# A change to a kernel

A Trainium2 kernel in raw Bass. Each change is traced through the code before it is run; then its result is given, and at the end why.

## The inputs

From the reference program:

~~~python
kernel_name = 'mk_conv_preact_d2_conv_nhwc256_r4_dc814e'
~~~

The reference program's inputs, by name, type and shape:

~~~text
x: float32 [32, 32, 32, 64]
L0_conv_q: float32 [2, 16]
L0_conv_Wk: float32 [64, 32]
L0_conv_Wv: float32 [64, 32]
L0_conv_Wmlp: float32 [32, 4]
L0_conv_alpha: float32 []
L0_conv_We: float32 [4, 3, 3, 64, 64]
L0_conv_be: float32 [4, 64]
L1_conv_t_in_w: float32 [256, 64]
L1_conv_t_conv_w: float32 [128, 4]
L1_conv_t_conv_b: float32 [128]
L1_conv_t_xproj_w: float32 [36, 128]
L1_conv_t_dt_w: float32 [128, 4]
L1_conv_t_dt_b: float32 [128]
L1_conv_t_A_log: float32 [128, 16]
L1_conv_t_D: float32 [128]
L1_conv_t_out_w: float32 [64, 128]
L1_conv_d_in_w: float32 [256, 64]
L1_conv_d_conv_w: float32 [128, 4]
L1_conv_d_conv_b: float32 [128]
L1_conv_d_xproj_w: float32 [36, 128]
L1_conv_d_dt_w: float32 [128, 4]
L1_conv_d_dt_b: float32 [128]
L1_conv_d_A_log: float32 [128, 16]
L1_conv_d_D: float32 [128]
L1_conv_d_out_w: float32 [64, 128]
~~~

## The kernel

This version passes the check below. Parts that the changes do not touch are left out, as marked.

~~~python
from contextlib import ExitStack
import concourse.bass as bass
from concourse import mybir
IMAGES, SIDE, CH = 32, 32, 64
HEADS, DIM_HEAD, EXPERTS, STEPS = 2, 16, 4, 3
PIX = SIDE * SIDE // 2
ROWS2 = SIDE // 2
INNER, STATES, TAPS = 128, 16, 4
SEQS = PIX // SIDE
UNITS = IMAGES * 4
MAIN, ANTI = 3 * 128, 3 * 64
PHASES = 2 * STEPS
PAD = TAPS - 1
WIDE = SIDE + PAD
def build(nc, x_in, wk, q, wvT, wmlp, alpha, we, be, mamba_w, out, mid_x, mid_n):
    f32, bf16 = mybir.dt.float32, mybir.dt.bfloat16
    ACT, ALU = mybir.ActivationFunctionType, mybir.AluOpType
    X = mybir.AxisListType.X
    ctx = ExitStack()
    def sb(name, shape, dt=f32):
        return ctx.enter_context(nc.sbuf_tensor(name, shape, dt))
    def sem(name):
        return ctx.enter_context(nc.semaphore(name))
    with ctx:
# ... lines 25 to 62 left out
            soft=sb("soft", [128, PIX]), relu=sb("relu", [128, PIX]),
# ... lines 64 to 79 left out
        dve_chain = sem("dve_chain")
        def anti_of(rows, half, e):
            return we_sb[rows, e, MAIN:].rearrange("p (d c) -> p d c", d=3)[:, :, 64 * half:64 * half + 64]
        first_loads = [(wk_sb[:], wk), (q_sb[:], q.partition_broadcast(128)), (wv_sb[:], wvT), (wmlp_sb[:], wmlp),
# ... lines 84 to 97 left out
        FIRST, EXPERT, MAMBA = 16 * len(first_loads), 16 * len(expert_loads), 16 * len(mamba_loads)
        norm_rows = nc.dram_tensor("norm_rows", (IMAGES, 128, ROWS2 * WIDE), f32, kind="Internal").ap()
# ... lines 100 to 110 left out
        def load_mamba(sp):
            for dst, src in mamba_loads:
                sp.dma_start(dst, src).then_inc(mamba_loaded, 16)
        def tap_diags(m):
            for k in range(TAPS):
                dg = nc.vector.tensor_scalar(tap_diag[m][:, k, :], ident[:], wc[m][:, k:k + 1], None, ALU.mult)
            dg.then_inc(diag_ready, 1)
# ... lines 118 to 144 left out
        def prepare_tensor(pe, part):
            if part < 2:
                pe.wait_ge(diag_ready, part + 1)
                nc.tensor.matmul(p_conv[2 + part][:], ones[:], tap_diag[part][:].rearrange("p k e -> p (k e)"),
                                 start=True, stop=True).then_inc(taps_spread, 1)
            else:
                pe.wait_ge(mamba_loaded, MAMBA)
                pe.wait_ge(route_ready, 1)
                for m in range(2):
                    nc.tensor.matmul(p_conv[m][:, 0:128], wdt_in[m][:], wdt_out[m][:],
                                     start=True, stop=True).then_inc(wdt_products, 1)
        def prepare_scalar(act):
            act.wait_ge(mamba_loaded, MAMBA)
            for m in range(2):
                nc.scalar.activation(wa[m][:], wa[m][:], ACT.Exp).then_inc(a_exp, 1)
# ... lines 160 to 176 left out
            def place(ap, fill, base, pattern, count):
                nc.gpsimd.affine_select(out=ap, in_=ap, compare_op=ALU.not_equal, fill=fill, base=base,
                                        pattern=pattern, channel_multiplier=1).then_inc(const_built, 1)
                pool.wait_ge(const_built, count)
# ... lines 181 to 287 left out
def stage1(nc, ctx, memory, x_in, mid_x, norm_rows, c):
    f32 = mybir.dt.float32
    ACT, ALU = mybir.ActivationFunctionType, mybir.AluOpType
    X = mybir.AxisListType.X
    TEAM = 4
    BODIES = IMAGES // (2 * TEAM)
    R = TEAM * 4 * HEADS * 2
    ZEROS, ZEROS_DVE = 2 * TEAM * 3, 2 * TEAM * 2 + 2
    def sb(name, shape, dt=f32):
        return memory.enter_context(nc.sbuf_tensor(name, shape, dt))
    def sem(name):
        return ctx.enter_context(nc.semaphore(name))
# ... lines 300 to 317 left out
    map_scratch = nc.dram_tensor("map_scratch", (2 * TEAM, PIX), f32, kind="Internal").ap()
# ... lines 319 to 341 left out
    p_route = memory.enter_context(nc.psum_tensor("p_route", [128, 512], f32))
    p_conv = [memory.enter_context(nc.psum_tensor(f"p_conv{a}", [128, 512], f32)) for a in team]
    p_modul = memory.enter_context(nc.psum_tensor("p_modul", [128, 512], f32))
    p_small = memory.enter_context(nc.psum_tensor("p_small", [128, 512], f32))
    p_gn = memory.enter_context(nc.psum_tensor("p_gn", [128, 512], f32))
    P_SWAP, P_SUM, P_LOGIT = slice(0, 1), slice(8, 10), slice(16, 16 + TEAM * EXPERTS)
    P_MEAN, P_VAR = slice(0, TEAM), slice(16, 16 + TEAM)
# ... lines 349 to 390 left out
    def ge(eng, s, value):
        if value > 0:
            eng.wait_ge(s, value)
    def each_phase(eng, slot):
        for i in range(BODIES):
            for k in range(PHASES):
                slot(i, k, i > 0 or k == PHASES - 1, i < BODIES - 1 or k < PHASES - 1)
    def norm_in_phase(i, k, before, after):
        if k == PHASES - 1:
            return (4 * i + 2, "in", 0) if after else None
        if k == 0:
            return (4 * i - 1 if before else 1, "in", 1)
        if k in (1, 2) and before:
            return (4 * i - 1 + k, "out", k - 1)
        return None
    def conv_taken(eng, i, k, a):
        if k < PHASES - 2:
            ge(eng, x_step, 16 * i + (4 * k + a + 1))
        else:
            ge(eng, x1_ready, 8 * i + (4 * (k - PHASES + 2) + a + 1))
    def fetch_fresh(sp, body, g):
        for a in team:
            sp.dma_start(fresh[g][a][:], x_in[2 * TEAM * body + TEAM * g + a]).then_inc(fresh_in[g], 16)
    def fetch_first(sp):
        for g in two:
            fetch_fresh(sp, 0, g)
    def store_x(sp, g, body=BODIES - 1):
        sp.wait_ge(x1_ready, 8 * body + 4 * g + 4)
        for a in team:
            sp.dma_start(mid_x[2 * TEAM * body + TEAM * g + a], x1[g][a][:]).then_inc(stored[g], 16)
    def store_norm(sp, g, body=BODIES - 1):
        sp.wait_ge(x_out, 2 * body + g + 1)
        for a in team:
            sp.dma_start(norm_rows[2 * TEAM * body + TEAM * g + a],
                         xn[g][a][:].rearrange("p j w -> p (j w)")).then_inc(stored[g], 16)
    def sync_program(sp):
        def fetch(body, g):
            for a in team:
                sp.dma_start(x1[g][a][:], x_in[2 * TEAM * body + TEAM * g + a]).then_inc(x_loaded[g], 16)
        def spread_map(P):
            sp.wait_ge(map_ready, P + 1)
            sp.dma_start(map_scratch[:], map_rows[:]).then_inc(map_stored, 16)
            ge(sp, padded_ready, 4 * P)
            sp.wait_ge(map_stored, 16 * P + 16)
            for h in two:
                rows = map_scratch[TEAM * h:TEAM * h + TEAM].rearrange("a n -> (a n)")
                sp.dma_start(map_all[CH * h:CH * h + CH, :, :].rearrange("p a n -> p (a n)"),
                             rows.partition_broadcast(CH)).then_inc(map_loaded, 16)
        def slot(i, k, before, after):
            spread_map(i * PHASES + k)
            if k in (0, 1) and after and i < BODIES - 1:
                sp.wait_ge(x_norm, 2 * i + k + 1)
                fetch_fresh(sp, i + 1, k)
            if k in (2, 3) and i:
                store_x(sp, k - 2, i - 1)
                store_norm(sp, k - 2, i - 1)
                sp.wait_ge(stored[k - 2], 32 * TEAM * i)
                fetch(i, k - 2)
# ... lines 449 to 451 left out
    def group_mean(pe, n):
        pe.wait_ge(gn_mean_in, n + 1)
        nc.tensor.matmul(p_gn[:, P_MEAN], c["group_mean"][:], moments[:, :, 0],
                         start=True, stop=True).then_inc(gn_mean, 1)
    def group_var(pe, n):
        pe.wait_ge(gn_var_in, n + 1)
        nc.tensor.matmul(p_gn[:, P_VAR], c["group_mean"][:], gn[:, 2, :],
                         start=True, stop=True).then_inc(gn_var, 1)
    def conv_main(pe, i, k, a):
        g, P = k % 2, i * PHASES + k
        bank = p_conv[a]
# ... lines 463 to 473 left out
    def conv_anti(pe, i, k, a):
        g, P = k % 2, i * PHASES + k
        bank = p_conv[a]
        pe.wait_ge(shifted_ready, 4 * P + a + 1)
        for dx in range(3):
            mm = nc.tensor.matmul(bank[:], w_mixed[g][a][:, 1, dx, :], shifted[g][a][:, :, dx:dx + SIDE],
                                  start=False, stop=(dx == 2))
        mm.then_inc(conv_done, 1)
    def last_conv(pe, a):
        conv_main(pe, BODIES - 1, PHASES - 1, a)
        if a == 2:
            group_mean(pe, 4 * BODIES - 2)
        conv_anti(pe, BODIES - 1, PHASES - 1, a)
        if a == 2:
            group_var(pe, 4 * BODIES - 2)
    def last_norm(pe):
        group_mean(pe, 4 * BODIES - 1)
        group_var(pe, 4 * BODIES - 1)
    def tensor_program(pe, prepare):
        def score(i, k, a):
            g, t = k % 2, k // 2
            P = i * PHASES + k
            if a == 0:
                ge(pe, parts_ready, P)
            if t == 0:
                pe.wait_ge(x_norm, 2 * i + g + 1)
            else:
                pe.wait_ge(x_step, 16 * i + (4 * (k - 2) + a + 1))
            mm = nc.tensor.matmul(p_route[:], route[:, 128 * a:128 * a + 128], xc[g][a][:], start=(a == 0), stop=(a == TEAM - 1))
            if a == TEAM - 1:
                mm.then_inc(score_done, 1)
        def swap(P):
            pe.wait_ge(top_ready, P + 1)
            nc.tensor.matmul(p_small[:, P_SWAP], c["neg_swap"][:], top[:], start=True, stop=True).then_inc(swap_done, 1)
        def total(P):
            pe.wait_ge(parts_ready, P + 1)
            nc.tensor.matmul(p_small[:, P_SUM], c["both_par"][:], parts[:], start=True, stop=True).then_inc(sum_done, 1)
        def logits(P):
            pe.wait_ge(ratios_ready, P + 1)
            nc.tensor.matmul(p_small[:, P_LOGIT], c["ones"][0:R, :], ratios[:], start=True, stop=True).then_inc(logit_done, 1)
        def modulation(P):
            pe.wait_ge(mod_w_ready, P + 1)
            ge(pe, map_ready, P)
            nc.tensor.matmul(p_modul[:], mod_w[:], attn[:], start=True, stop=True).then_inc(modul_done, 1)
        def slot(i, k, before, after):
            norm = norm_in_phase(i, k, before, after)
            P = i * PHASES + k
            last = (i, k - 1) if k else (i - 1, PHASES - 1)
            runs_conv = k > 0 or before
            if runs_conv:
                conv_main(pe, *last, 0)
            score(i, k, TEAM - 1)
            if runs_conv:
                conv_anti(pe, *last, 0)
            swap(P)
            if norm:
                group_mean(pe, norm[0])
            if runs_conv:
                conv_main(pe, *last, 1)
            else:
                prepare(pe, 0)
            total(P)
            if norm:
                group_var(pe, norm[0])
            if runs_conv:
                conv_anti(pe, *last, 1)
            else:
                prepare(pe, 1)
            logits(P)
            modulation(P)
            if runs_conv:
                for a in (2, 3):
                    conv_main(pe, *last, a)
                    conv_anti(pe, *last, a)
            else:
                prepare(pe, 2)
            if after:
                for a in range(TEAM - 1):
                    score(*((i, k + 1) if k < PHASES - 1 else (i + 1, 0)), a)
# ... lines 553 to 562 left out
    def group_root(act, n):
        act.wait_ge(gn_v, n + 1)
        nc.scalar.activation(gn[:, 4, :], gn[:, 3, :], ACT.Ln).then_inc(gn_ln, 1)
        act.wait_ge(gn_ln, n + 1)
        nc.scalar.activation(gn[:, 5, :], gn[:, 4, :], ACT.Exp, scale=-0.5).then_inc(gn_rs, 1)
    def norm_apply(act, n, kind, pair):
        act.wait_ge(gn_scale, n + 1)
        for a in team:
            src, dst = ((fresh[pair][a][:], xc[pair][a][:]) if kind == "in" else
                        (x1[pair][a][:].rearrange("p (j w) -> p j w", w=SIDE), xn[pair][a][:, :, PAD:]))
            o = nc.scalar.activation(dst, src, ACT.Identity, scale=gn[:, 9, a:a + 1], bias=gn[:, 7, a:a + 1])
        o.then_inc(x_norm if kind == "in" else x_out, 1)
    def shift(act, P, g, a):
        ge(act, conv_done, 4 * (P - 2) + a + 1)
        act.wait_ge(padded_ready, 4 * P + a + 1)
        nc.scalar.copy(shifted[g][a][0:64, 0:ROWS2 - 1, :], padded[g][a][0:64, 1:, :])
        nc.scalar.copy(shifted[g][a][64:128, 1:ROWS2, :],
                       padded[g][a][64:128, :ROWS2 - 1, :]).then_inc(shifted_ready, 1)
    def last_shifts(act):
        for a in (2, 3):
            shift(act, BODIES * PHASES - 1, 1, a)
    def last_root(act, g):
        group_root(act, 4 * BODIES - 2 + g)
    def last_apply(act, g):
        norm_apply(act, 4 * BODIES - 2 + g, "out", g)
    def scalar_program(act, prepare):
        def step_out(i, k, a):
            g = k % 2
            act.wait_ge(conv_done, 4 * (i * PHASES + k) + a + 1)
            nc.scalar.activation(xc[g][a][:], p_conv[a][:], ACT.Identity,
                                 bias=bias[g][:, a:a + 1]).then_inc(x_step, 1)
        def scale_experts(P, a):
            ge(act, w_ready, 4 * P + a - 1)
            b = a % 2
            nc.scalar.mul(mix0[b][:], c["we"][:, 0, :], wsel[:, a, 0:1]).then_inc(scaled, 1)
        def slot(i, k, before, after):
            P, g = i * PHASES + k, k % 2
            norm = norm_in_phase(i, k, before, after)
            steps = 1 <= k <= PHASES - 2
            act.wait_ge(neg_top_ready, P + 1)
            ge(act, modul_done, P)
            nc.scalar.activation(attn[:], p_route[0:R, :], ACT.Exp, bias=neg_top[:],
                                 accum_out=parts[0:R, 1:2]).then_inc(exp_done, 1)
            if steps:
                step_out(i, k - 1, 0)
            if norm:
                group_root(act, norm[0])
            act.wait_ge(wexp_in, P + 1)
            nc.scalar.activation(prob[:], logit[:], ACT.Exp, scale=1.0 / 1.5).then_inc(wexp_done, 1)
            if steps:
                step_out(i, k - 1, 1)
            act.wait_ge(modul_done, P + 1)
            ge(act, map_stored, 16 * P)
            nc.scalar.activation(map_rows[:], p_modul[0:2 * TEAM, :], ACT.Identity, bias=1.0).then_inc(map_ready, 1)
            if P == 0:
                prepare(act)
                act.wait_ge(*c["experts_loaded"])
            act.wait_ge(wsel_ready, P + 1)
            scale_experts(P, 0)
            scale_experts(P, 1)
            if norm:
                norm_apply(act, *norm)
            if steps:
                step_out(i, k - 1, 2)
            scale_experts(P, 2)
            scale_experts(P, 3)
            if steps:
                step_out(i, k - 1, 3)
            shift(act, P, g, 0)
            shift(act, P, g, 1)
            if after:
                shift(act, P, g, 2)
                shift(act, P, g, 3)
# ... lines 636 to 639 left out
    def gpsimd_program(pool):
        for g in two:
            for a in team:
                nc.gpsimd.memset(padded[g][a][:, :, 0:1], 0.0).then_inc(zeroed, 1)
                nc.gpsimd.memset(padded[g][a][:, :, SIDE + 1:], 0.0).then_inc(zeroed, 1)
                nc.gpsimd.memset(xn[g][a][:, :, 0:PAD], 0.0).then_inc(zeroed, 1)
        def slot(i, k, before, after):
            P, g = i * PHASES + k, k % 2
            pool.wait_ge(map_loaded, 32 * P + 32)
            for a in team:
                ge(pool, conv_done, 4 * (P - 2) + a + 1)
                nc.gpsimd.tensor_tensor(padded[g][a][:, :, 1:SIDE + 1],
                                        map_all[:, a, :].rearrange("p (j w) -> p j w", j=ROWS2),
                                        xc[g][a][:].rearrange("p (j w) -> p j w", j=ROWS2),
                                        ALU.mult).then_inc(padded_ready, 1)
        each_phase(pool, slot)
    n_links = [0]
    def chain(dve, ins):
        n_links[0] += 1
        ins.then_inc(link, 1)
        dve.wait_ge(link, n_links[0])
    def norm_moments(dve, src):
        for a in team:
            st = nc.vector.bn_stats(stats[:, a, :], src[a][:])
        chain(dve, st)
        nc.vector.memset(hold[:], 0.0)
        for a in team:
            ag = nc.vector.bn_aggr(moments[:, a, :], stats[:, a, :])
        ag.then_inc(gn_mean_in, 1)
    def norm_variance_in(dve, n, free=None):
        dve.wait_ge(gn_mean, n + 1)
        if free:
            ge(dve, *free)
        chain(dve, nc.vector.tensor_copy(gn[:, 0, :], p_gn[:, P_MEAN]))
        chain(dve, nc.vector.tensor_tensor(gn[:, 1, :], moments[:, :, 0], gn[:, 0, :], ALU.subtract))
        chain(dve, nc.vector.tensor_tensor(gn[:, 2, :], gn[:, 1, :], gn[:, 1, :], ALU.mult))
        nc.vector.tensor_tensor(gn[:, 2, :], gn[:, 2, :], moments[:, :, 1], ALU.add).then_inc(gn_var_in, 1)
    def norm_variance(dve, n):
        dve.wait_ge(gn_var, n + 1)
        nc.vector.tensor_scalar(gn[:, 3, :], p_gn[:, P_VAR], 1e-5, None, ALU.add).then_inc(gn_v, 1)
    def norm_scale(dve, n):
        dve.wait_ge(gn_rs, n + 1)
        for src_r, dst_r in ((5, 8), (8, 9)):
            chain(dve, nc.vector.tensor_tensor(gn[:, 6, :], gn[:, src_r, :], gn[:, src_r, :], ALU.mult))
            chain(dve, nc.vector.tensor_tensor(gn[:, 6, :], gn[:, 6, :], gn[:, 3, :], ALU.mult))
            chain(dve, nc.vector.tensor_scalar(gn[:, 6, :], gn[:, 6, :], -0.5, 1.5, ALU.mult, ALU.add))
            chain(dve, nc.vector.tensor_tensor(gn[:, dst_r, :], gn[:, 6, :], gn[:, src_r, :], ALU.mult))
        nc.vector.scalar_tensor_tensor(gn[:, 7, :], gn[:, 0, :], -1.0, gn[:, 9, :],
                                       ALU.mult, ALU.mult).then_inc(gn_scale, 1)
    def step_last(dve, i, g, some):
        k = 2 * (STEPS - 1) + g
        dve.wait_ge(x_loaded[g], 16 * TEAM * i + 16 * TEAM)
        for a in some:
            dve.wait_ge(conv_done, 4 * (i * PHASES + k) + a + 1)
            nc.vector.scalar_tensor_tensor(x1[g][a][:], p_conv[a][:], bias[g][:, a:a + 1], x1[g][a][:],
                                           ALU.add, ALU.add).then_inc(x1_ready, 1)
    def x1_complete(dve, i, g):
        dve.wait_ge(x1_ready, 8 * i + 4 * g + 4)
    def mix_first(dve, P, g, a):
        dve.wait_ge(scaled, 4 * P + a + 1)
        nc.vector.scalar_tensor_tensor(mix0[a % 2][:], c["we"][:, 1, :], wsel[:, a, 1:2], mix0[a % 2][:],
                                       ALU.mult, ALU.add).then_inc(mix_ready, 1)
    def mix_second(dve, P, g, a):
        dve.wait_ge(mix_ready, 8 * P + (1, 2, 5, 6)[a])
        nc.vector.scalar_tensor_tensor(mix0[a % 2][:], c["we"][:, 2, :], wsel[:, a, 2:3], mix0[a % 2][:],
                                       ALU.mult, ALU.add).then_inc(mix_ready, 1)
    def mix_last(dve, P, g, a):
        dve.wait_ge(mix_ready, 8 * P + (3, 4, 7, 8)[a])
        ge(dve, conv_done, 4 * (P - 2) + a + 1)
        nc.vector.scalar_tensor_tensor(w_mixed[g][a][:].rearrange("p m d c -> p (m d c)"), c["we"][:, 3, :],
                                       wsel[:, a, 3:4], mix0[a % 2][:], ALU.mult, ALU.add).then_inc(w_ready, 1)
    def norm_first(dve):
        nc.vector.memset(top[64:128, :], 0.0).then_inc(zeroed_dve, 1)
        nc.vector.memset(parts[64:128, :], 0.0).then_inc(zeroed_dve, 1)
        dve.wait_ge(fresh_in[0], 16 * TEAM)
        norm_moments(dve, fresh[0])
        norm_variance_in(dve, 0)
        norm_variance(dve, 0)
        norm_scale(dve, 0)
        for g in two:
            for a in team:
                nc.vector.memset(shifted[g][a][0:64, ROWS2 - 1, :], 0.0).then_inc(zeroed_dve, 1)
                nc.vector.memset(shifted[g][a][64:128, 0, :], 0.0).then_inc(zeroed_dve, 1)
# ... lines 723 to 738 left out
    def vector_program(dve, prepare):
        def slot(i, k, before, after):
            g, t = k % 2, k // 2
            P = i * PHASES + k
            runs_conv = k > 0 or before
            def late(stage, *images):
                if runs_conv:
                    for a in images:
                        stage(dve, P - 1, 1 - g, a)
            norm = norm_in_phase(i, k, before, after)
            if norm:
                number, kind, pair = norm
# ... lines 751 to 753 left out
            if k == PHASES - 1:
                ending = (i, 0)
            elif k == 0 and before:
                ending = (i - 1, 1)
            else:
# ... lines 759 to 806 left out
            def per_image(j):
                return col[:, j, :].unsqueeze(2).broadcast_to([128, TEAM, EXPERTS])
            nc.vector.tensor_tensor(logit[:], logit[:], per_image(0), ALU.subtract).then_inc(wexp_in, 1)
            dve.wait_ge(wexp_done, P + 1)
# ... lines 811 to 849 left out
        step_last(dve, BODIES - 1, 1, (0, 1))
    return dict(
        fetch_first=fetch_first, store_x=store_x, store_norm=store_norm, sync=sync_program,
        tensor=tensor_program, last_conv=last_conv, last_norm=last_norm,
# ... lines 854 to 858 left out
def stage2(nc, ctx, memory, mid_x, norm_rows, out, c, early, s1):
    f32, bf16 = mybir.dt.float32, mybir.dt.bfloat16
    ACT, ALU = mybir.ActivationFunctionType, mybir.AluOpType
    ident, wi_rows, wi_cols, w_rows, w_cols, d_diag, wcb, wbc, wdt, wdtb, wa, wo = (
        c[k] for k in ("ident", "wi_rows", "wi_cols", "w_rows", "w_cols", "d_diag", "wcb", "wbc", "wdt", "wdtb", "wa", "wo"))
    N = STATES
    HALF = SIDE // 2
    ROWS, COLS = 0, 1
    BODIES = IMAGES - 2
    DEEP = 8
    LAG = 5
    AHEAD = 4
    CHUNK = 2
    CHUNKS = N // CHUNK
    PAIRS = N // 2
    BY_POOL = (0, 8)
    BY_DVE = tuple(p for p in range(PAIRS) if 2 * p not in BY_POOL)
    POOL_LEAD = 6
    MOVE_LEAD = 2
    AT = dict(project_out=7, leave=8, hold_rows=1,
              project_in=9, project_z=10, silus=11, project_bc=12, project_dt=12, copy_rows=13, soft=13,
              sum_dt=0, copy_dt=1, dtx=5, copy_dtx=15)
    def sb(name, shape, dt=f32):
        return memory.enter_context(nc.sbuf_tensor(name, shape, dt))
    def ps(name):
        return memory.enter_context(nc.psum_tensor(name, [128, 512], f32))
    def sem(name):
        return ctx.enter_context(nc.semaphore(name))
    two, four = range(2), range(4)
    norm_in, xconv, soft, relu, dt, dtx, bc_rows = (
        early[k] for k in ("norm_in", "xconv", "soft", "relu", "dt", "dtx", "bc_rows"))
    bc_all = [sb(f"bc_all{k}", [128, CHUNK, 2, PIX]) for k in range(CHUNKS - 1)]
    pool_drive = [sb(f"pool_drive{b}", [128, 2, PIX]) for b in two]
    decays = sb("decays", [128, DEEP, PIX])
    state = sb("state", [128, DEEP, PIX])
    read = sb("read", [128, DEEP, PIX])
    bc_all.append(sb(f"bc_all{CHUNKS - 1}", [128, CHUNK, 2, PIX]))
    gate = early["gate"] + [sb(f"gate{n}", [128, PIX]) for n in (2, 3)]
    rows_out = sb("rows_out", [128, SIDE, ROWS2])
    gated = [sb(f"gated{b}", [128, PIX]) for b in two]
# ... lines 899 to 901 left out
    bc_scratch = [nc.dram_tensor(f"bc_scratch{b}", (STATES, 2, PIX), f32, kind="Internal").ap() for b in two]
    p_a = ps("p_a")
    p_drive = memory.enter_context(nc.psum_tensor("p_drive", [128, 4, 512], f32))
# ... lines 905 to 907 left out
    STORED = 16 * IMAGES
    norm_loaded = [sem(f"norm_loaded{h}") for h in two]
    resid_loaded = sem("resid_loaded")
    out_stored = sem("out_stored")
# ... lines 912 to 936 left out
    proj_done = sem("proj_done")
    left = sem("left")
    cols_ready = sem("cols_ready")
    decay_zeroed = sem("decay_zeroed")
    def ge(eng, s, value):
        if value > 0:
            eng.wait_ge(s, value)
    def gate_of(unit):
        m, half, image = unit
        if m == ROWS:
            return half + 2 * image if image < 2 else half + 2
        return half + 2 * (image - IMAGES + 2) if image >= IMAGES - 2 else half
    def each_unit(eng, slot):
        first = [(ROWS, v % 2, v // 2) for v in range(4)]
        last = [(COLS, v % 2, IMAGES - 2 + v // 2) for v in range(4)]
        def around(i):
            return [(ROWS, 1, i + 1), (COLS, 0, i), (COLS, 1, i), (ROWS, 0, i + 2), (ROWS, 1, i + 2),
                    (COLS, 0, i + 1), (COLS, 1, i + 1)]
        opening = first + [(COLS, 0, 0), (COLS, 1, 0)]
        for v in range(4):
            slot(v, v % 2, opening[v - 1] if v else None, *opening[v:v + 3])
        for i in range(BODIES):
            units = around(i)
            for v in range(4):
                slot(4 * i + 4 + v, v % 2, *units[v:v + 4])
        for v in range(4):
            slot(UNITS - 4 + v, v % 2, last[v - 1] if v else (ROWS, 1, IMAGES - 1),
                 *(last + [None, None])[v:v + 3])
    def store_rows(sp, u):
        b = u % 2
        sp.wait_ge(rows_copied, u + 1)
        for j in two:
            sp.dma_start(bc_scratch[b][:, j, :], bc_rows[b][STATES * j:STATES * j + STATES, :]).then_inc(rows_stored, 16)
        sp.wait_ge(rows_stored, 32 * u + 32)
    def spread_chunk(sp, u, k):
        ge(sp, read_done, PAIRS * u + k + 1 - PAIRS)
        part = bc_scratch[u % 2][CHUNK * k:CHUNK * k + CHUNK].rearrange("s j n -> (s j n)")
        sp.dma_start(bc_all[k][:].rearrange("p s j n -> p (s j n)"),
                     part.partition_broadcast(128)).then_inc(bc_loaded[k], 16)
    def spread_first(sp):
        store_rows(sp, 0)
        sp.wait_ge(s1["x_norm"], 8)
        sp.wait_ge(s1["conv_done"], 92)
        sp.wait_ge(s1["w_ready"], 96)
        for k in range(CHUNKS - 1):
            spread_chunk(sp, 0, k)
    def spread_rest(sp):
        sp.wait_ge(s1["stored"][0], STORED)
        spread_chunk(sp, 0, CHUNKS - 1)
    def fetch_norm(sp, image, before):
        for h in two:
            ge(sp, z_done, before + h)
            rows = norm_rows[image, CH * h:CH * h + CH, :]
            sp.dma_start(norm_in[h][0:CH, :], rows).then_inc(norm_loaded[h], 16)
            sp.dma_start(norm_in[h][CH:128, 1:], rows[:, 0:SEQS * WIDE - 1]).then_inc(norm_loaded[h], 16)
    def fetch_first(sp):
        fetch_norm(sp, 0, -1)
    def fetch_second(sp):
        fetch_norm(sp, 1, 1)
    def sync_program(sp):
        def store(image):
            sp.wait_ge(left, 4 * image + 6 if image < IMAGES - 1 else UNITS)
            sp.dma_start(out[image], result[:].rearrange("p j w -> p (j w)")).then_inc(out_stored, 16)
        def fetch_resid(image):
            sp.wait_ge(out_stored, 16 * image)
            sp.dma_start(resid[:], mid_x[image]).then_inc(resid_loaded, 16)
        for u in range(1, UNITS):
            store_rows(sp, u)
            for k in range(CHUNKS):
# ... lines 1006 to 1012 left out
                fetch_norm(sp, 2, 3)
            elif u % 4 == 3:
                store(image)
                if image + 3 < IMAGES:
                    fetch_norm(sp, image + 3, u)
            elif u % 4 == 0 and u > 4:
                fetch_resid(image + 1)
        fetch_resid(IMAGES - 1)
        store(IMAGES - 1)
        sp.wait_ge(out_stored, 16 * IMAGES)
    def rows_of(half):
        return norm_in[half][:].rearrange("p (q t) -> p q t", t=WIDE)
    def project_conv(pe, u, unit):
        m, half, image = unit
        if m == ROWS:
            pe.wait_ge(norm_loaded[half], 32 * image + 32)
        else:
            pe.wait_ge(cols_ready, image + 1)
        ge(pe, left, u - 2)
        ge(pe, rows_copied, u)
        if m == ROWS:
            for pair in two:
                mm = nc.tensor.matmul(p_a[:], w_rows[:, pair, :],
                                      rows_of(half)[:, :, PAD - 2 * pair:PAD - 2 * pair + SIDE],
                                      start=(pair == 0), stop=(pair == 1))
        else:
            for p, terms in ((0, ((0, 0), (1, 1), (2, 2))), (1, ((3, 0), (4, 1)))):
                for n, shift in terms:
                    mm = nc.tensor.matmul(p_a[:, 256 * p:256 * p + 256], w_cols[:, n, :],
                                          cols_in[:, HALF * half:HALF * half + HALF, 2 - shift:2 - shift + ROWS2],
                                          start=(shift == 0), stop=((n, shift) == terms[-1]))
        mm.then_inc(conv_done, 1)
    def project_z(pe, u, unit):
        m, half, _ = unit
        ge(pe, dt_ready, u)
        if m == ROWS:
            nc.tensor.matmul(p_b[:], wi_rows[0:CH, INNER:], rows_of(half)[0:CH, :, PAD:],
                             start=True, stop=True).then_inc(z_done, 1)
        else:
            for p in two:
                mm = nc.tensor.matmul(p_b[:, 256 * p:256 * p + 256], wi_cols[p][:, INNER:],
                                      cols_in[:, HALF * half:HALF * half + HALF, 2:], start=True, stop=True)
            mm.then_inc(z_done, 1)
    def project_bc(pe, u, b, unit):
        m = unit[0]
        pe.wait_ge(xconv_ready, u + 1)
        nc.tensor.matmul(p_a[0:2 * N, :], wbc[m][:], xconv[b][:],
                         start=True, stop=True).then_inc(bc_done, 1)
    def project_dt(pe, u, b, unit):
        m = unit[0]
        pe.wait_ge(xconv_ready, u + 1)
        pe.wait_ge(gate_ready, u + 1)
        nc.tensor.matmul(p_b[:], wdt[m][:], xconv[b][:], start=True, stop=True).then_inc(dtraw_done, 1)
    def sum_dt(pe, u):
        pe.wait_ge(relu_done, u + 1)
        nc.tensor.matmul(p_b[:], ident[:], relu[:], start=True, stop=False)
        pe.wait_ge(soft_steps, 3 * u + 3)
        nc.tensor.matmul(p_b[:], ident[:], soft[:], start=False, stop=True).then_inc(dt_summed, 1)
    def project_in(pe, h):
        if h == 0:
            pe.wait_ge(c["mamba_ready"], 1)
            pe.wait_ge(s1["exp_done"], 24)
            pe.wait_ge(s1["parts_ready"], 24)
            pe.wait_ge(s1["map_ready"], 24)
        project_conv(pe, h, (ROWS, h, 0))
        project_z(pe, h, (ROWS, h, 0))
    def project_rest(pe, h):
        project_bc(pe, h, h, (ROWS, h, 0))
        project_dt(pe, h, h, (ROWS, h, 0))
    def tensor_program(pe):
        def add_skip(u, b, unit):
            ge(pe, gated_done, u)
            nc.tensor.matmul(p_y[:], d_diag[unit[0]][:], xconv[b][:], start=True, stop=False).then_inc(skip_added, 1)
        def add_state(u, b, s):
            pe.wait_ge(read_done, PAIRS * u + s // 2 + 1)
            nc.tensor.matmul(p_y[:], ident[:], read[:, s % DEEP, :], start=False, stop=(s == N - 1)).then_inc(y_added, 1)
        def project_out(u, b, unit, rows_used):
            m, half, _ = unit
            pe.wait_ge(rows_copied, rows_used)
            pe.wait_ge(gated_done, u + 1)
            if m == ROWS:
                mm = nc.tensor.matmul(p_a[CH * half:CH * half + CH, :], wo[0][:], gated[b][:],
                                      start=True, stop=True)
            else:
                pe.wait_ge(resid_loaded, 16 * unit[2] + 16)
                nc.tensor.matmul(p_a[:, 0:256], ident[:],
                                 resid[:].rearrange("p (j w) -> p w j", w=SIDE)[:, HALF * half:HALF * half + HALF, :],
                                 start=True, stop=False)
                by_parity = gated[b][:].rearrange("p (n r) -> p n r", r=2)
                for p in two:
                    mm = nc.tensor.matmul(p_a[CH * p:CH * p + CH, 0:256], wo[1][:], by_parity[:, :, p],
                                          start=False, stop=True)
            mm.then_inc(proj_done, 1)
        def slot(u, b, before, unit, after, later):
            for s in range(N):
                if s == LAG:
                    add_skip(u, b, unit)
                if s >= LAG:
                    add_state(u, b, s - LAG)
                elif before:
                    add_state(u - 1, 1 - b, N - LAG + s)
                if s == AT["project_out"] and before:
                    project_out(u - 1, 1 - b, before, u + 2 if after else UNITS)
                if s == AT["project_in"] and later:
                    if u == 2:
                        pe.wait_ge(padded, 1)
                    project_conv(pe, u + 2, later)
                if s == AT["project_z"] and later:
                    project_z(pe, u + 2, later)
                if s == AT["project_bc"] and later:
                    project_bc(pe, u + 2, b, later)
                if s == AT["project_dt"] and later:
                    project_dt(pe, u + 2, b, later)
                if s == AT["sum_dt"] and after:
                    sum_dt(pe, u + 1)
        pe.wait_ge(s1["gn_v"], 16)
        each_unit(pe, slot)
        for s in range(N - LAG, N):
            add_state(UNITS - 1, 1, s)
        project_out(UNITS - 1, 1, (COLS, 1, IMAGES - 1), UNITS)
    def in_order(bank, m):
        if m == ROWS:
            return bank[:].rearrange("p (q t) -> p q t", t=SIDE)
        return bank[:].rearrange("p (r w j) -> p w j r", r=2, w=HALF)
    def same_shape(ap, m):
        if m == ROWS:
            return ap.rearrange("p (q t) -> p q t", t=SIDE)
        return ap.rearrange("p (w j r) -> p w j r", w=HALF, r=2)
    def silus(act, u, b, unit):
        m = unit[0]
        act.wait_ge(conv_done, u + 1)
        ge(act, skip_added, u - 1)
        ge(act, dtx_ready, u - 1)
        nc.scalar.activation(same_shape(xconv[b][:], m), in_order(p_a, m), ACT.Silu,
                             bias=wcb[m][:]).then_inc(xconv_ready, 1)
        act.wait_ge(z_done, u + 1)
        ge(act, gated_done, u - 3)
        if u == 2:
            act.wait_ge(s1["stored"][0], STORED)
        nc.scalar.activation(same_shape(gate[gate_of(unit)][:], m), in_order(p_b, m), ACT.Silu).then_inc(gate_ready, 1)
    def exp_ln_tables():
        nc.scalar.preload_act_table_set("natural_log_exp_and_others")
    def copy_rows(act, u, b):
        ge(act, rows_stored, 32 * (u - 1))
        act.wait_ge(bc_done, u + 1)
        nc.scalar.copy(bc_rows[b][:], p_a[0:2 * STATES, :]).then_inc(rows_copied, 1)
    def copy_dt(act, u, b):
        act.wait_ge(dt_summed, u + 1)
        ge(act, decay_done, N * (u - 1))
        nc.scalar.copy(dt[b][:].rearrange("p q t -> p (q t)"), p_b[:]).then_inc(dt_ready, 1)
    def copy_dtx(act, u, b):
        act.wait_ge(dtx_ready, u + 1)
        ge(act, drive_done, len(BY_DVE) * u)
        nc.scalar.copy(p_dtx[:], dtx[b][:]).then_inc(dtx_copied, 1)
    def soft_step(act, u, m, k):
        if k == 0:
            act.wait_ge(dtraw_done, u + 1)
            ge(act, dt_summed, u)
            nc.scalar.activation(soft[:], p_b[:], ACT.Abs, bias=wdtb[m][:]).then_inc(soft_steps, 1)
            nc.scalar.activation(relu[:], p_b[:], ACT.Relu, bias=wdtb[m][:]).then_inc(relu_done, 1)
        elif k == 1:
            act.wait_ge(soft_steps, 3 * u + 1)
            nc.scalar.activation(soft[:], soft[:], ACT.Exp, scale=-1.0).then_inc(soft_steps, 1)
        else:
            act.wait_ge(soft_steps, 3 * u + 2)
            nc.scalar.activation(soft[:], soft[:], ACT.Ln, bias=1.0).then_inc(soft_steps, 1)
    def decay(act, u, b, m, s):
        if s == 0:
            act.wait_ge(dt_ready, u + 1)
        ge(act, scan_done, PAIRS * u + s // 2 + 1 - DEEP // 2)
        nc.scalar.activation(decays[:, s % DEEP, :].rearrange("p (q t) -> p q t", t=SIDE)[:, :, 1:],
                             dt[b][:, :, 1:], ACT.Exp, scale=wa[m][:, s:s + 1]).then_inc(decay_done, 1)
    def move_drive(act, u, s):
        n = BY_POOL.index(s)
        act.wait_ge(pool_drive_done, len(BY_POOL) * u + n + 1)
        ge(act, scan_done, PAIRS * u + s // 2 - 1)
        nc.scalar.copy(p_drive[:, s % 4:s % 4 + 2, :], pool_drive[n][:]).then_inc(drive_moved, 1)
    def silus_of(act, h):
        silus(act, h, h, (ROWS, h, 0))
        exp_ln_tables()
    def softplus_of(act, h):
        copy_rows(act, h, h)
        for k in range(3):
            soft_step(act, h, ROWS, k)
    def copy_dt_of(act, h):
        copy_dt(act, h, h)
    def decay_first(act):
        copy_dtx(act, 0, 0)
        act.wait_ge(decay_zeroed, 1)
        for s in range(AHEAD):
            decay(act, 0, 0, ROWS, s)
    def scalar_program(act, last_root, last_apply):
        def leave_rows(u, b, unit):
            _, half, image = unit
            rows = slice(CH * half, CH * half + CH)
            act.wait_ge(proj_done, u + 1)
            if u == 0:
                act.wait_ge(s1["stored"][1], STORED)
            ge(act, cols_ready, image)
            nc.scalar.copy(rows_out[rows, :, :].rearrange("p w j -> p j w"),
                           p_a[rows, :].rearrange("p (j w) -> p j w", w=SIDE)).then_inc(left, 1)
        def leave_cols(u, unit):
            _, half, image = unit
            act.wait_ge(proj_done, u + 1)
            ge(act, out_stored, 16 * image)
            cols = slice(HALF * half, HALF * half + HALF)
            nc.scalar.copy(result[:, :, cols].rearrange("p j w -> p w j"),
                           p_a[:, 0:256].rearrange("p (w j) -> p w j", w=HALF)).then_inc(left, 1)
        def hold_rows(rows_unit, cols_unit):
            act.wait_ge(left, rows_unit + 1)
            if cols_unit is not None:
                act.wait_ge(z_done, cols_unit + 1)
            nc.scalar.copy(cols_in[:, :, 2:], rows_out[:]).then_inc(cols_ready, 1)
        def slot(u, b, before, unit, after, later):
            for s in range(N):
                if u == 0 and s == 1:
                    silus_of(act, 1)
                elif u == 0 and s == 2:
                    softplus_of(act, 1)
                elif u == 0 and s == 3:
                    last_root(act, 1)
                elif u == 0 and s == 6:
                    last_apply(act, 1)
                if s + AHEAD < N:
                    decay(act, u, b, unit[0], s + AHEAD)
                elif after:
                    decay(act, u + 1, 1 - b, after[0], s + AHEAD - N)
                if s + MOVE_LEAD in BY_POOL:
                    move_drive(act, u, s + MOVE_LEAD)
                elif s + MOVE_LEAD - N in BY_POOL and after:
                    move_drive(act, u + 1, s + MOVE_LEAD - N)
                if s == AT["hold_rows"] and unit[:2] == (COLS, 1) and u < UNITS - 3:
                    hold_rows(u - 2, u)
                if s == AT["leave"] + 1 and u in (2, UNITS - 4):
                    hold_rows(u - 1, None if u == 2 else u + 1)
                if s == AT["leave"] and before:
                    if before[0] == ROWS:
                        leave_rows(u - 1, 1 - b, before)
                    else:
                        leave_cols(u - 1, before)
                if s == AT["silus"] and later:
                    silus(act, u + 2, b, later)
                    exp_ln_tables()
                if s == AT["copy_rows"] and later:
                    copy_rows(act, u + 2, b)
                if AT["soft"] <= s < AT["soft"] + 3 and later:
                    soft_step(act, u + 2, later[0], s - AT["soft"])
                if s == (AT["copy_dt"] if u else 4) and after:
                    copy_dt(act, u + 1, 1 - b)
                if s == AT["copy_dtx"] and after:
                    copy_dtx(act, u + 1, 1 - b)
        act.wait_ge(s1["x1_ready"], 30)
        move_drive(act, 0, 0)
        each_unit(act, slot)
        leave_cols(UNITS - 1, (COLS, 1, IMAGES - 1))
    def gpsimd_program(pool):
        def read_states(u, b, s):
            pool.wait_ge(bc_loaded[s // CHUNK], 16 * u + 16)
            ge(pool, y_added, N * u + s + 2 - DEEP)
            pool.wait_ge(scan_done, PAIRS * u + s // 2 + 1)
            if u == 0 and s == DEEP - 2:
                pool.wait_ge(s1["stored"][0], STORED)
            nc.gpsimd.tensor_tensor(read[:, s % DEEP:s % DEEP + 2, :], state[:, s % DEEP:s % DEEP + 2, :],
                                    bc_all[s // CHUNK][:, :, 1, :], ALU.mult).then_inc(read_done, 1)
        def make_dtx(u, b):
            pool.wait_ge(dt_ready, u + 1)
            ge(pool, dtx_copied, u - 1)
            nc.gpsimd.tensor_tensor(dtx[b][:], dt[b][:].rearrange("p q t -> p (q t)"), xconv[b][:],
                                    ALU.mult).then_inc(dtx_ready, 1)
        def make_drive(u, b, s):
            n = BY_POOL.index(s)
            pool.wait_ge(bc_loaded[s // CHUNK], 16 * u + 16)
            if n == 0:
                pool.wait_ge(dtx_ready, u + 1)
            ge(pool, drive_moved, len(BY_POOL) * (u - 1) + n + 1)
            nc.gpsimd.tensor_tensor(pool_drive[n][:], dtx[b][:].unsqueeze(1).broadcast_to([128, 2, PIX]),
                                    bc_all[s // CHUNK][:, :, 0, :], ALU.mult).then_inc(pool_drive_done, 1)
        def slot(u, b, before, unit, after, later):
            for s in range(N):
                if s + POOL_LEAD in BY_POOL:
                    make_drive(u, b, s + POOL_LEAD)
                elif s + POOL_LEAD - N in BY_POOL and after:
                    make_drive(u + 1, 1 - b, s + POOL_LEAD - N)
                if s % 2:
                    read_states(u, b, s - 1)
                if s == AT["dtx"] and after:
                    make_dtx(u + 1, 1 - b)
        make_dtx(0, 0)
# ... lines 1301 to 1303 left out
    def zero_decays(dve):
        dve.wait_ge(s1["padded_ready"], 96)
        dve.wait_ge(s1["map_stored"], 16 * 24)
        dve.wait_ge(s1["modul_done"], 24)
        nc.vector.memset(decays[:].rearrange("p s (q t) -> p s q t", t=SIDE)[:, :, :, 0:1], 0.0).then_inc(decay_zeroed, 1)
    def vector_program(dve, last_norm):
        def make_drives(u, p):
            if p == BY_DVE[0]:
                dve.wait_ge(dtx_copied, u + 1)
            dve.wait_ge(bc_loaded[p], 16 * u + 16)
            ge(dve, scan_done, PAIRS * u + p - 1)
            nc.vector.tensor_tensor(p_drive[:, 2 * (p % 2):2 * (p % 2) + 2, :], bc_all[p][:, :, 0, :],
                                    p_dtx[:].unsqueeze(1).broadcast_to([128, 2, PIX]), ALU.mult).then_inc(drive_done, 1)
        def scan_pair(u, p):
            dve.wait_ge(decay_done, N * u + 2 * p + 2)
            if p in BY_DVE:
                dve.wait_ge(drive_done, len(BY_DVE) * u + BY_DVE.index(p) + 1)
            else:
                dve.wait_ge(drive_moved, len(BY_POOL) * u + BY_POOL.index(2 * p) + 1)
            ge(dve, read_done, PAIRS * u + p + 1 - DEEP // 2)
            at = 2 * p % DEEP
            nc.vector.tensor_tensor_scan(state[:, at:at + 2, :].rearrange("p s n -> p (s n)"),
                                         decays[:, at:at + 2, :].rearrange("p s n -> p (s n)"),
                                         p_drive[:, 2 * (p % 2):2 * (p % 2) + 2, :].rearrange("p s n -> p (s n)"), 0.0,
                                         ALU.mult, ALU.add).then_inc(scan_done, 1)
        def apply_gate(u, b, unit):
            dve.wait_ge(y_added, N * u + N)
            dve.wait_ge(gate_ready, u + 1)
            ge(dve, proj_done, u - 1)
            nc.vector.tensor_tensor(gated[b][:], gate[gate_of(unit)][:], p_y[:], ALU.mult).then_inc(gated_done, 1)
        def slot(u, b, before, unit, after, later):
            if u == 1:
                for g in two:
                    dve.wait_ge(s1["stored"][g], STORED)
                nc.vector.memset(cols_in[:, :, 0:2], 0.0).then_inc(padded, 1)
            for half in two:
                p = 4 * half
                scan_pair(u, p)
                if u == 0 and half == 0:
                    last_norm(dve, 1)
                make_drives(u, p + 1)
                if u == 0 and half == 0:
                    last_norm(dve, 2)
                make_drives(u, p + 2)
                scan_pair(u, p + 1)
                if u == 0 and half == 0:
                    last_norm(dve, 3)
                if half == 0 and before:
                    apply_gate(u - 1, 1 - b, before)
                scan_pair(u, p + 2)
                make_drives(u, p + 3)
                scan_pair(u, p + 3)
        each_unit(dve, slot)
        apply_gate(UNITS - 1, 1, (COLS, 1, IMAGES - 1))
    return dict(
        fetch_first=fetch_first, spread_first=spread_first, spread_rest=spread_rest, fetch_second=fetch_second,
        sync=sync_program, project_in=project_in, project_rest=project_rest, sum_dt=sum_dt, tensor=tensor_program,
        silus=silus_of, softplus=softplus_of, copy_dt=copy_dt_of, decay_first=decay_first, scalar=scalar_program,
        gpsimd=gpsimd_program, zero_decays=zero_decays, vector=vector_program)
def kernel(**inputs):
    import numpy as np
    import concourse.bacc as bacc
    from concourse import mybir as mb
    from concourse.bass_utils import run_bass_kernel_spmd as run
    f32 = mb.dt.float32
    nc = bacc.Bacc("TRN2", target_bir_lowering=False, num_devices=1)
    arrays = {}
    def give(name, a):
        a = np.ascontiguousarray(a)
        arrays[name] = a
        return nc.dram_tensor(name, a.shape, f32, kind="ExternalInput").ap()
    def both(a):
        return np.concatenate([a, a], axis=0)
    x = np.asarray(inputs["x"]).reshape(32, 16, 2, 32, 64).transpose(0, 2, 4, 1, 3).reshape(32, 128, 512)
    wv = np.asarray(inputs["L0_conv_Wv"])
# ... lines 1379 to 1406 left out
    out = nc.dram_tensor("out_0", (32, 128, 512), f32, kind="ExternalOutput").ap()
    mid_x = nc.dram_tensor("mid_x", (32, 128, 512), f32, kind="Internal").ap()
    mid_n = nc.dram_tensor("mid_n", (32, 128, 512), f32, kind="Internal").ap()
    build(nc, *args, mamba_w, out, mid_x, mid_n)
    got = run(nc, [arrays], core_ids=[0]).results[0]["out_0"]
    return np.ascontiguousarray(
        np.asarray(got).reshape(32, 2, 64, 16, 32).transpose(0, 3, 1, 4, 2).reshape(32, 32, 32, 64))
~~~

## The check

Each version is built for the chip and then run in the instruction-level simulator with its race detector on. The run must end, and the outputs must be finite and agree with the reference within bounds. A version can fail by a data race, a semaphore race, a deadlock, NaN or inf, wrong values, a read of memory that it has not written, or a refusal by the build. The simulator fills memory that was never written with NaN and refuses most reads of bytes that still belong to an earlier tile.

## Change 1, to the kernel above

~~~diff
--- before.py
+++ after.py
@@ -875,9 +875,12 @@
     BY_DVE = tuple(p for p in range(PAIRS) if 2 * p not in BY_POOL)
     POOL_LEAD = 6
     MOVE_LEAD = 2
-    AT = dict(project_out=7, leave=8, hold_rows=1,
-              project_in=9, project_z=10, silus=11, project_bc=12, project_dt=12, copy_rows=13, soft=13,
-              sum_dt=0, copy_dt=1, dtx=5, copy_dtx=15)
+    AT = dict(hold_rows=1, project_in=5, sum_dt=5, copy_dt=6, dtx=7, silus=8, project_bc=10, copy_rows=11, soft=11,
+              project_out=13, leave=14, copy_dtx=15)
+    AT_OUT_FIRST = dict(AT, project_out=6, leave=7, project_in=8, project_bc=10)
+    OUT_FIRST = (2, UNITS - 4)
+    def at(u):
+        return AT_OUT_FIRST if u in OUT_FIRST else AT
     def sb(name, shape, dt=f32):
         return memory.enter_context(nc.sbuf_tensor(name, shape, dt))
     def ps(name):
@@ -1028,7 +1031,7 @@
             pe.wait_ge(norm_loaded[half], 32 * image + 32)
         else:
             pe.wait_ge(cols_ready, image + 1)
-        ge(pe, left, u - 2)
+        ge(pe, left, u - 2 if u - 2 in OUT_FIRST else u - 3)
         ge(pe, rows_copied, u)
         if m == ROWS:
             for pair in two:
@@ -1104,27 +1107,30 @@
                                           start=False, stop=True)
             mm.then_inc(proj_done, 1)
         def slot(u, b, before, unit, after, later):
+            when = at(u)
             for s in range(N):
+                if s == when["sum_dt"] and after:
+                    sum_dt(pe, u + 1)
+                if s == when["project_in"] and s == LAG and later:
+                    project_conv(pe, u + 2, later)
+                    project_z(pe, u + 2, later)
                 if s == LAG:
                     add_skip(u, b, unit)
                 if s >= LAG:
                     add_state(u, b, s - LAG)
                 elif before:
                     add_state(u - 1, 1 - b, N - LAG + s)
-                if s == AT["project_out"] and before:
-                    project_out(u - 1, 1 - b, before, u + 2 if after else UNITS)
-                if s == AT["project_in"] and later:
+                if s == when["project_out"] and before:
+                    rows = u + 2 if u in OUT_FIRST else u + 3
+                    project_out(u - 1, 1 - b, before, min(rows, UNITS))
+                if s == when["project_in"] and s > LAG and later:
                     if u == 2:
                         pe.wait_ge(padded, 1)
                     project_conv(pe, u + 2, later)
-                if s == AT["project_z"] and later:
                     project_z(pe, u + 2, later)
-                if s == AT["project_bc"] and later:
+                if s == when["project_bc"] and later:
                     project_bc(pe, u + 2, b, later)
-                if s == AT["project_dt"] and later:
                     project_dt(pe, u + 2, b, later)
-                if s == AT["sum_dt"] and after:
-                    sum_dt(pe, u + 1)
         pe.wait_ge(s1["gn_v"], 16)
         each_unit(pe, slot)
         for s in range(N - LAG, N):
@@ -1243,9 +1249,9 @@
                     move_drive(act, u + 1, s + MOVE_LEAD - N)
                 if s == AT["hold_rows"] and unit[:2] == (COLS, 1) and u < UNITS - 3:
                     hold_rows(u - 2, u)
-                if s == AT["leave"] + 1 and u in (2, UNITS - 4):
+                if s == at(u)["leave"] + 1 and u in OUT_FIRST:
                     hold_rows(u - 1, None if u == 2 else u + 1)
-                if s == AT["leave"] and before:
+                if s == at(u)["leave"] and before:
                     if before[0] == ROWS:
                         leave_rows(u - 1, 1 - b, before)
                     else:
@@ -1257,7 +1263,7 @@
                     copy_rows(act, u + 2, b)
                 if AT["soft"] <= s < AT["soft"] + 3 and later:
                     soft_step(act, u + 2, later[0], s - AT["soft"])
-                if s == (AT["copy_dt"] if u else 4) and after:
+                if s == AT["copy_dt"] and after:
                     copy_dt(act, u + 1, 1 - b)
                 if s == AT["copy_dtx"] and after:
                     copy_dtx(act, u + 1, 1 - b)
@@ -1348,10 +1354,10 @@
                 scan_pair(u, p + 1)
                 if u == 0 and half == 0:
                     last_norm(dve, 3)
+                scan_pair(u, p + 2)
+                make_drives(u, p + 3)
                 if half == 0 and before:
                     apply_gate(u - 1, 1 - b, before)
-                scan_pair(u, p + 2)
-                make_drives(u, p + 3)
                 scan_pair(u, p + 3)
         each_unit(dve, slot)
         apply_gate(UNITS - 1, 1, (COLS, 1, IMAGES - 1))
~~~

### Trace

1. The hunks, in order.
 - AT is retimed: project_in 9→5, sum_dt 0→5, copy_dt 1→6, dtx 5→7, silus 11→8, project_bc 12→10, copy_rows and soft 13→11, project_out 7→13, leave 8→14. AT_OUT_FIRST serves slots 2 and 124.
 - `project_conv`: the `left` wait becomes u-3, or u-2 after an OUT_FIRST slot (bank p_a).
 - PE `slot`: sum_dt, conv and z now come before `add_skip` at s = 5. project_out waits `rows_copied` u+3. z follows conv, and dt follows bc (p_a, p_b, p_y).
 - ACT: hold_rows and leave use `at(u)`.
 - ACT: copy_dt is at 6 in slot 0 too.
 - DVE: apply_gate moves behind `scan_pair(u, p + 2)` and `make_drives(u, p + 3)`.

2. Do the new tables lack a key that is used? The keys project_z and project_dt are gone, and so are their readers in the printed slots. Pool uses `AT["dtx"]` and ACT uses silus, copy_rows, soft, copy_dt and copy_dtx, all present. No KeyError arises.

3. Does PE at s = 5 deadlock against ACT? `project_z` waits `ge(pe, dt_ready, u)`, here dt_ready ≥ u+2, raised by copy_dt(u+1) at ACT s = 6. That needs dt_summed, which PE has already issued (sum_dt comes first).
 - ACT before it needs decay 10 (scan_done ≥ 8u+2) and `move_drive` for s = 8 (scan_done ≥ 8u+3).
 - DVE reaches scan pair 2 before apply_gate. Pair 2 needs decay_done 16u+6 (ACT s = 1) and read_done 8u-1, from the previous slot's Pool reads.
 - None of these needs PE past s = 4, so the cycle does not form.

4. Slot 0: ACT s = 2 does softplus_of(1), giving rows_copied 2 and soft_steps 6, so PE's sum_dt(1) and conv(2) pass. ACT s = 6 has last_apply(1) first, fed by DVE's `last_norm(dve, 3)` after scan pair 1. Its body is left out, but its place is unchanged. scan_done 3 then follows, copy_dt(1) runs and z(2) passes.

5. Can silus(u+2) at s = 8 stall? It needs skip_added u+1 from PE s = 5, after z. `add_skip` waits gated_done ≥ u. apply_gate(u-1) waits y_added 16u (PE s = 4), gate_ready u and proj_done u-2, all earlier. It also needs dtx_ready u+1, an earlier Pool result. The chain moves.

6. Bank p_a in a normal slot u: conv(u+2) at 5, silus reads, bc at 10, copy_rows reads, project_out(u-1) at 13, leave at 14.
 - conv waits left ≥ u-1, which is exactly leave(u-2) from slot u-1.
 - bc waits xconv_ready.
 - project_out waits rows_copied u+3, which is copy_rows(u+2), at ACT s = 11.
 - Slot 1: project_out(0) waits 4, given by unit 3's copy.
 - Slot 60: conv(62) waits left 59.
 While a later conv exists, each reader is covered.

7. OUT_FIRST slot 2: project_out(1) at 6 waits rows_copied 4; leave is at 7 (left 2); hold_rows at ACT s = 8 comes before silus in the same s; conv(4) at PE s = 8 waits left 2, cols_ready 1 and padded 1. Slot 124: hold_rows(123, 125) waits left 124 and z_done 126, the latter from slot 123; conv(126) waits cols_ready 32 and left 124. Slot 3's conv(5) waits left 2. All are satisfiable and cover their data.

8. Bank p_b: sum_dt(u+1) waits relu_done, and both PSUM reads of that unit's soft_step precede it on ACT. z waits copy_dt, dt waits gate_ready, and the next sum_dt waits relu_done. `soft` is rewritten after dt_summed ≥ u+2. These reads and writes stay ordered.

9. DVE: make_drives(3) writes p_drive slots 2 and 3 after scan_done 8u+2, so pair 1 has finished. move_drive writes slots 0 and 1 after scan_done 8u+3. Moving apply_gate alters neither guard.

10. Sync: store(0) waits left 6, now ACT slot 6, s = 14. Chunks of unit 7 need unit 6's last read anyway. Copy of unit 10 in slot 8 needs unit 8's rows stored. Part of this loop is left out, but the printed waits show no cycle.

11. The last slots have no later conv, and conv is the only PE instruction that waits on `left`. What orders project_out against the preceding leave there?
 - Slot 126: project_out(125) waits gated_done 126. DVE's apply_gate(125) now follows scan pair 2 of unit 126, which needs decay 5 of that unit (ACT slot 126, s = 1). leave(124), ACT slot 125 s = 14, precedes it. ACT's queue is strict FIFO and that decay's completion is awaited, so this pair is covered.
 - Slot 127: project_out(126) waits gated_done 127, behind decay_done 16·127+6, again after leave(125) at ACT slot 126 s = 14. This pair is covered as well.

12. The tail: after `each_unit`, PE issues add_state for 11 to 15 and `project_out(UNITS - 1, 1, (COLS, 1, IMAGES - 1), UNITS)`, which writes `p_a[:, 0:256]`. Its waits are rows_copied 128, gated_done 128 and resid_loaded 512. The reader at stake is leave_cols(126), `nc.scalar.copy(result[...], p_a[:, 0:256]...)`, in ACT slot 127 at s = 14.
 - rows_copied 128 is reached in slot 125, before that leave.
 - resid_loaded 512: fetch_resid(31) waits out_stored 496, so store(30), so left 126. leave(126) gives left 127, which is not included.
 - gated_done 128: apply_gate(127) waits y_added 2048, gate_ready 128 and proj_done 126. Scan pair 7 waits decay_done 2048.

13. Where is decay 15 of unit 127 issued? `if s + AHEAD < N` makes it ACT s = 11. With `after` None, no decay, move_drive or copy_dt follows. leave(126) at s = 14 therefore comes after every ACT instruction that DVE, Pool or PE waits for.
 In the old table leave was at 8. Decays 12 to 15 (s = 8 to 11) were queued with or after it; the last three follow it on ACT's FIFO and gated unit 127's scans, hence its gated_done. Moving leave to 14 cuts that indirect edge.

14. Does leave(126)'s own wait help? It waits proj_done 127, which orders it after project_out(126) only. PE does not wait back: apply_gate(127) asks only proj_done 126. Final project_out(127) begins with an identity matmul, start=True, over the same 256 columns, all partitions, same bank. A read of unit 126's result and a write of unit 127's are unordered. The Trainium skill's PSUM page says TensorE and ScalarE on one bank and quadrant at once collide, and asks for a semaphore guard by bank.

15. Forecast: slots 0 to 127 should run without a cycle, and their p_a reuse is guarded. The fault met is at the tail: PE project_out(127) against ACT leave_cols(126) on p_a, with no semaphore path between them on any schedule. Add_states and the gate may leave time for the copy, so values may survive, but the race detector should report the missing order.

Verdict before the run: it fails with a data race (chance of passing: 7 in 100).

### Result

The version failed with a data race.

~~~text
PsumBankConflict: PSUM bank conflict (core 0): PE WRITE(p_a) and the earlier Activation READ(p_a) both use PSUM bank 0, partitions 0-31, and nothing orders them: the earlier instruction is Activation instruction #4155 and engine PE is only synchronized with Activation instructions through #4154.
Prior Instruction I-28575 : ACT TensorCopy wait:S[out_stored]>=496 out=[dt.float32@result_set:[[512, 128], [1, 16], [32, 16]]] in=[dt.float32@p_a_set:[[512, 128], [1, 256]]]  update:S[left]++1
Current Instruction I-37276 :  PE Matmult wait:S[resid_loaded]>=512 out=[dt.float32@p_a_set:[[512, 128], [1, 256]]] in=[dt.float32@resid_set+16:[[512, 128], [1, 16], [32, 16]], dt.float32@ident_set:[[128, 128], [1, 128]]] start_tensor_calc=True stop_tensor_calc=False tile_size=(128, 128) tile_position=(0, 0) 
~~~

## Trying a fix

Steps 12 to 14 found this. I-28575, Activation #4155, is `leave_cols` of unit 126, which raises `left` to 127. I-37276 is the identity matmul of `project_out` for unit 127, and PE is synchronized only through #4154. The write must wait for `left` 127.

~~~diff
--- before.py
+++ after.py
@@ -1094,4 +1094,5 @@
             pe.wait_ge(rows_copied, rows_used)
             pe.wait_ge(gated_done, u + 1)
+            ge(pe, left, u)
             if m == ROWS:
                 mm = nc.tensor.matmul(p_a[CH * half:CH * half + CH, :], wo[0][:], gated[b][:],
~~~

`project_out` of unit u now waits for the preceding leave, so the tail waits for `left` 127. The leave of unit 126 needs `proj_done` 127 and `out_stored` 496, both independent of the tail write, so no cycle forms. Elsewhere a conv already awaited the same count. The remaining risk is a fault hidden in the last few instructions. Chance of passing: 94 in 100.

The patched version passed the check.

The run confirms that the patch cures the fault in the simulator; the patched version was not run on a chip. The forecast's "Elsewhere a conv already awaited the same count" is false for slots 2, 124, 126 and 127. In slots 2 and 124 `project_out` comes before that slot's conv, and the conv before it awaits one count less; slots 126 and 127 have no conv; in all four the decay behind `gated_done` gave the order. The wait takes back no part of the change, and no other place to mend shows.

## Why change 1 failed

The deciding rule comes from the Trainium skill's PSUM page: two engines' accesses to one bank and quadrant need a semaphore order, here TensorE's write after ScalarE's read. Before change 1, decays 13 to 15 followed the leave on ACT's FIFO and carried that order.

On a chip the hazard is real: an overlap raises `PSUM_COLLISION` and corrupts the read. The remaining add_states and the gate may let the copy finish first (not run).

The trace in hindsight. Step 13 decided it, with steps 12 and 14, and all three hold. Step 11's covers for slots 126 and 127 recount correctly, and the same kind of cover orders `project_out` in slots 2 and 124, which step 7 does not spell out.

Step 1's "u-2 after an OUT_FIRST slot" is wrong as worded: the conv issued in such a slot takes that count, as step 7 has it. Step 4 leans on the left-out body of `last_norm`, and step 10 on the partly left-out sync loop. The patched version differs by one added line and ran to the end, so both doubts about a deadlock close for the simulator. The closing guess in step 15 that values may survive stays not run.

To carry over. When a PSUM reader is moved later in an engine's queue, list for each next writer of that bank, the one after the last loop trip included, the wait that covers the reader. If the order came from a later instruction on the reader's queue, check that an instruction whose completion the writer awaits, directly or through other engines, still follows it.
